# A change to a kernel

A Trainium2 kernel in raw Bass. Each change is traced through the code before it is run; then its result is given, and at the end why.

## The inputs

From the reference program:

~~~python
kernel_name = 'mk_gnn_resnorm_d1_gnn_r64_507f1e'
_drawn_inputs = setup_inputs
def setup_inputs(seed: int=0):
    np.random.seed(seed)
    _w = jnp.asarray
    def _rec_inputs():
        import jax
        import jax.numpy as jnp
        _gk = jax.random.key(seed)
        x = -0.0003713 + 1 * jax.random.normal(jax.random.fold_in(_gk, 1), (50000, 256), jnp.float32)
        src = jax.random.randint(jax.random.fold_in(_gk, 2), (12500,), 0, 50000, jnp.int32)
        dst = jnp.minimum((50000 * jax.random.uniform(jax.random.fold_in(_gk, 3), (12500,)) ** 2.0).astype(jnp.int32), 49999)
        _o = jnp.argsort(dst, stable=True)
        src = src[_o]
        dst = dst[_o]
        edge_type_8 = jax.random.randint(jax.random.fold_in(_gk, 12), (12500,), 0, 8, jnp.int32)
        return (x, src, dst, edge_type_8)
    x, src, dst, edge_type_8 = _rec_inputs()
    def _L0_gnn_setup():
        import jax, jax.numpy as jnp
        import numpy as np
        N_NODES = 50000
        N_EDGES = 12500
        IN_FEAT = 256
        OUT_FEAT = 256
        NUM_RELS = 8
        ALPHA = 0.5
        key = jax.random.key(seed)
        k1, k2, k3, k4, k5, k6 = jax.random.split(key, 6)
        x = jax.random.normal(k1, (N_NODES, IN_FEAT), dtype=jnp.float32)
        edge_index = jax.random.randint(k2, (2, N_EDGES), 0, N_NODES, dtype=jnp.int64)
        edge_type = jax.random.randint(k3, (N_EDGES,), 0, NUM_RELS, dtype=jnp.int64)
        gain = float(np.sqrt(2.0))
        lim_w = gain * float(np.sqrt(6.0 / (IN_FEAT + OUT_FEAT)))
        weight = jax.random.uniform(k4, (NUM_RELS, IN_FEAT, OUT_FEAT), dtype=jnp.float32, minval=-lim_w, maxval=lim_w)
        loop_weight = jax.random.uniform(k5, (IN_FEAT, OUT_FEAT), dtype=jnp.float32, minval=-lim_w, maxval=lim_w)
        h_bias = jnp.zeros((OUT_FEAT,), dtype=jnp.float32)
        return {'edge_index': edge_index, 'x': x, 'edge_type': edge_type, 'weight': weight, 'h_bias': h_bias, 'loop_weight': loop_weight}
    _L0_gnn_all = _L0_gnn_setup()
    _L0_gnn_in = {k: v for k, v in _L0_gnn_all.items() if k in ('weight', 'h_bias', 'loop_weight')}
    del _L0_gnn_all
    return {'x': x, 'src': src, 'dst': dst, 'edge_type_8': edge_type_8, 'L0_gnn_weight': _L0_gnn_in['weight'], 'L0_gnn_h_bias': _L0_gnn_in['h_bias'], 'L0_gnn_loop_weight': _L0_gnn_in['loop_weight']}
def setup_inputs(seed=0):
    import zlib
    import numpy as np
    out = dict(_drawn_inputs(seed))
    spreads = {'L0_gnn_h_bias': (0.0, 0.1)}
    factors = {}
    for name, (base, spread) in spreads.items():
        noise = np.random.default_rng([zlib.crc32(name.encode()), seed]).standard_normal(out[name].shape)
        drawn = base * np.exp(spread * noise) if base else spread * noise
        out[name] = jnp.asarray(drawn.astype(out[name].dtype))
    for name, factor in factors.items():
        out[name] = (out[name] * factor).astype(out[name].dtype)
    return out
~~~

## The kernel

This version passes the check below. Parts that the changes do not touch are left out, as marked.

~~~python
from contextlib import ExitStack
import numpy as np
import concourse.bass as bass
from concourse import mybir
ALU = mybir.AluOpType
ACT = mybir.ActivationFunctionType
F32 = mybir.dt.float32
F32R = mybir.dt.float32r
I32 = mybir.dt.int32
AX_X = mybir.AxisListType.X
P = 128
SKIP = 1 << 20
EPS = 1e-5
RUN = P - 1
XT_RING = 2
Y_RING = 4
BLOCK_RING = 4
LATE = 3
ROWS_RING = 4
FIX_RING = 8
FIRST = 8
DENSE = 4
class Phase:
    def __init__(self, kinds, n, before):
        self.kinds, self.n, self.size = kinds, n, len(kinds)
        self.before = dict(before)
    def after(self):
        return {k: v + self.n * self.kinds.count(k) for k, v in self.before.items()}
class Pair:
    def __init__(self, phases, at, s, j):
        self.phases, self.at, self.s, self.j = phases, at, s, j
        self.phase = phases[at]
        self.kind = self.phase.kinds[j]
        self.looped = not isinstance(s, int)
    def count(self, kinds):
        ph = self.phase
        fixed = sum(ph.before[k] + ph.kinds[:self.j].count(k) for k in kinds)
        per = sum(ph.kinds.count(k) for k in kinds)
        return self.s * per + fixed
    def fixed(self, kinds):
        ph = self.phase
        mine = sum(ph.before[k] + ph.kinds[:self.j].count(k) for k in kinds)
        return mine if self.looped else mine + self.s * sum(ph.kinds.count(k) for k in kinds)
    def turns(self, kinds, ring):
        ph = self.phase
        per = sum(ph.kinds.count(k) for k in kinds)
        if self.looped:
            assert per % ring == 0, (ph.kinds, kinds, ring)
            return self.s * (per // ring) + self.fixed(kinds) // ring
        return self.fixed(kinds) // ring
    def ahead(self, d):
        if self.looped:
            k = self.j + d
            step, j = k // self.phase.size, k % self.phase.size
            return Pair(self.phases, self.at, self.s + step if step else self.s, j)
        at, k = self.at, self.s * self.phase.size + self.j + d
        while k < 0:
            at -= 1
            if at < 0:
                return None
            k += self.phases[at].n * self.phases[at].size
        while k >= self.phases[at].n * self.phases[at].size:
            k -= self.phases[at].n * self.phases[at].size
            at += 1
            if at == len(self.phases):
                return None
        return Pair(self.phases, at, k // self.phases[at].size, k % self.phases[at].size)
def nth(p, kind, n):
    way = 1 if n > 0 else -1
    d = 0
    while n:
        d += way
        q = p.ahead(d)
        if q is None:
            return None
        if q.kind == kind:
            n -= way
    return q
def walk(eng, phases, step):
    for at, ph in enumerate(phases):
        peel = ph.n < 4
        def once(s):
            for j in range(ph.size):
                step(Pair(phases, at, s, j))
# ... lines 85 to 92 left out
def past(eng, sem):
    eng.sem_inc(sem, 1)
def wait(eng, sem, value):
    if isinstance(value, int) and value <= 0:
        return
    eng.wait_ge(sem, value)
def gnn_layernorm_kernel(nc, x, src, dst, rel, weight, bias, loop_weight, out):
    N, D = x.shape
    E = src.shape[0]
    R = weight.shape[0]
    KT = D // P
    C = float(np.float32(0.5) ** np.float32(0.5))
    EC = -(-E // P)
    EROWS, EREST = E // EC, E % EC
    MT = (E + R * (P - 1)) // P
    MPAIRS = -(-MT // 2)
    MTP = 2 * MPAIRS
    FT = -(-E // RUN)
    FPAIRS = -(-FT // 2)
    FTP = 2 * FPAIRS
    BROWS = 4 * P
    BLOCKS = N // BROWS
    LEFT = N - BLOCKS * BROWS
    assert 2 * P < LEFT < 3 * P and KT == 2 and FTP * RUN >= E
    REST = LEFT - 2 * P
    MAIN = 2 * BLOCKS + 2
    first, dense = FIRST, DENSE
    thin = MPAIRS // 8 - dense
    mix_rest = MPAIRS % 8
    fix_rest = FPAIRS % 8
    pause = MAIN - 8 * first - 8 * dense - 16 * thin - 2 * mix_rest - FPAIRS
    assert pause >= 4
    phases, before = [], {"m": 0, "g": 0, "f": 0}
    for kinds, n in (("m" * 8, first), ("gm" * 8, dense), ("gmm" * 8, thin), ("gmm" * mix_rest, 1), ("m" * pause, 1),
                     ("fm" * 8, FPAIRS // 8), ("m" * fix_rest + "f" * fix_rest, 1)):
        if kinds and n:
            phases.append(Phase(kinds, n, before))
            before = phases[-1].after()
    assert before == {"m": MAIN, "g": MPAIRS, "f": FPAIRS}
    FIX_FROM = MAIN - FPAIRS
    BEHIND = 4
    EARLY = FPAIRS - 3
    def written(fixed_main):
        return fixed_main // 2 - 3
    EARLY_ROW, EARLY_STEP = BROWS * written(FIX_FROM + BEHIND) - 3 * BROWS // 4, BROWS // 4
    assert all(EARLY_ROW + EARLY_STEP * i <= BROWS * written(FIX_FROM + i // 2 + BEHIND) for i in range(2 * EARLY))
    SORT_PER = 7
    assert EC % (2 * SORT_PER) == 0
    WINDOWS = 10
    CHUNKS = FTP // WINDOWS
    assert CHUNKS * WINDOWS == FTP and CHUNKS % 2 == 0 and WINDOWS <= 4 * BLOCK_RING
    UNIT = 8
    UNITS = -(-FTP // UNIT)
    KEYS = 1 + UNITS * UNIT * RUN + 1
    MROWS = FTP * RUN + 1
    grouped = nc.dram_tensor("grouped", (P * MTP, 2), I32).ap()
    message_rows = nc.dram_tensor("message_rows", (MROWS, D), F32).ap()
    padded_dst = nc.dram_tensor("padded_dst", (KEYS,), I32).ap()
    with ExitStack() as ctx:
        def sb(name, shape, dt):
            return ctx.enter_context(nc.sbuf_tensor(name, shape, dt))
        def sem(name):
            return ctx.enter_context(nc.semaphore(name))
# ... lines 156 to 158 left out
        w_main = sb("w_main", [P, KT * D], F32)
# ... lines 160 to 163 left out
        xt_high = sb("xt_high", [P, Y_RING, 2 * D], F32R)
        xt_low = sb("xt_low", [P, Y_RING, 2 * D], F32R)
        xt_full = sb("xt_full", [P, Y_RING, 2 * D], F32)
        gathered = sb("gathered", [P, 2 * ROWS_RING, D], F32)
        message_out = sb("message_out", [P, 4, D], F32)
        message_in = sb("message_in", [P, 8, D], F32)
        keys = sb("keys", [P, 2, UNIT * RUN], I32)
        same = sb("same", [P, 4, P], F32)
        ident = sb("ident", [P, P], F32)
        bias_b = sb("bias_b", [P, D], F32)
        list_at = sb("list_at", [P, MTP, 2], I32)
        src_at, edge_at = list_at[:, :, 0], list_at[:, :, 1]
        fix_at = sb("fix_at", [P, FTP], I32)
        src_stage = sb("src_stage", [P, 16], I32)
# ... lines 178 to 202 left out
        at = [0]
        def scratch(n, dt=F32):
            a = work[:, at[0]:at[0] + n]
            at[0] += n
            assert at[0] <= work.shape[1]
            return a if dt == F32 else a.bitcast(dt)
# ... lines 209 to 212 left out
        count, total, prior, tiles_f, incl, start, offset, tot_f = (scratch(R) for _ in range(8))
# ... lines 214 to 217 left out
        upper, ones = scratch(P), scratch(P)
# ... lines 219 to 225 left out
        xt_ps = [ctx.enter_context(nc.psum_tensor(f"xt_ps{i}", [P, 2 * D], F32)) for i in range(XT_RING)]
        y_ps = [ctx.enter_context(nc.psum_tensor(f"y_ps{i}", [P, 2 * D], F32)) for i in range(Y_RING)]
        misc_ps = ctx.enter_context(nc.psum_tensor("misc_ps", [P, 512], F32))
# ... lines 229 to 236 left out
        counts_ready = sem("counts_ready")
        counts_summed = sem("counts_summed")
# ... lines 239 to 252 left out
        low_done = sem("low_done")
# ... lines 254 to 300 left out
        def block_rows(table, b):
            return table[bass.ds(b * BROWS, BROWS), :].rearrange("(p t) d -> p t d", t=4)
        def ln_group(p):
            n = p.fixed("mf")
            return p.turns("mf", 2), (n // 2) % 4, n % 2
        def y_tile(p, t):
            if p.kind == "f":
                return y_fix[:, p.fixed("f") % FIX_RING, t, :]
            m = p.fixed("m")
            return y_out[:, (m // 2) % BLOCK_RING, 2 * (m % 2) + t, :]
        def has_carry(p, t):
            return t == 0 or nth(p, "f", 1) is not None
        def sort_step(p):
            return p.count("m") if p.at == 0 and not p.looped and p.s == 0 else None
        def product_tile(p, t):
            q = p.fixed("mgf")
            if p.kind == "f":
                return y_ps[(q + 2 * t) % Y_RING][:, 0:D]
            return y_ps[q % Y_RING][:, t * D:(t + 1) * D]
# ... lines 320 to 322 left out
        def needs_repair(eng):
            eng.wait_ge(flag_ready, 1)
            return eng.value_load(repair_flag[0:1, 0:1], min_val=0, max_val=1 << 20) > 0
# ... lines 326 to 333 left out
            def load_block(b, slot):
                if isinstance(b, int) and b == BLOCKS:
                    sp.dma_start(x_in[:, slot, 0:2, :], x[b * BROWS:b * BROWS + 2 * P, :].rearrange("(p t) d -> p t d", t=2)).then_inc(x_loaded[slot], 16)
                    sp.dma_start(x_in[0:REST, slot, 2, :], x[N - REST:N, :]).then_inc(x_rest_loaded, 16)
                elif not isinstance(b, int) or b < BLOCKS:
                    sp.dma_start(x_in[:, slot, :, :], block_rows(x, b)).then_inc(x_loaded[slot], 16)
# ... lines 340 to 363 left out
            def load_keys(u, slot):
                sp.dma_start(keys[:, slot, :], padded_dst[bass.ds(u * (UNIT * RUN) + 1, UNIT * RUN)].partition_broadcast(P)).then_inc(keys_loaded[slot], 16)
            for u in range(2):
                load_keys(u, u)
            def load_messages(i, slot):
                for t in range(2):
                    sp.dma_start(message_in[:, 2 * slot + t, :], message_rows[bass.ds((i + t) * RUN, P), :]).then_inc(message_loaded[slot], 16)
            def step(p):
                if p.kind == "f":
                    slot = p.fixed("f") % 4
                    following = p.count("f") + 4
                    if p.looped or following < FPAIRS:
                        sp.wait_ge(product, p.count("mgf") + 1)
                        load_messages(following * 2, slot)
                    if slot == 3:
                        unit = p.turns("f", 4)
                        uslot = (p.fixed("f") // 4) % 2
                        if p.looped or unit + 2 < UNITS:
                            sp.wait_ge(same_built, (unit + 1) * UNIT)
                            load_keys(unit + 2, uslot)
                after_p = p.ahead(5)
                if not p.looped and after_p is not None and after_p.kind == "f" and after_p.count("f") == 0:
                    for i in range(2):
                        sp.wait_ge(scattered[i], 32 * ((MPAIRS + 1 - i) // 2))
                    for f in range(min(4, FPAIRS)):
                        load_messages(2 * f, f)
                if p.kind != "m" or p.fixed("m") % 2 == 0:
                    return
                b, slot = p.turns("m", 2), (p.fixed("m") // 2) % BLOCK_RING
                if p.looped or b + 4 <= BLOCKS:
                    sp.wait_ge(turned, p.count("mgf") + 1)
                    load_block(b + 4, slot)
                if p.looped or b >= LATE:
                    store_block(b - LATE, (slot - LATE) % BLOCK_RING, nth(p, "m", -2 * LATE))
            def store_block(b, slot, ends):
                sp.wait_ge(normed, ends.count("mf") + 1)
                if isinstance(b, int) and b == BLOCKS:
                    sp.dma_start(out[b * BROWS:b * BROWS + 2 * P, :].rearrange("(p t) d -> p t d", t=2), y_out[:, slot, 0:2, :]).then_inc(stored[slot], 16)
                    sp.dma_start(out[N - REST:N, :], y_out[0:REST, slot, 2, :]).then_inc(rest_stored, 16)
                else:
                    sp.dma_start(block_rows(out, b), y_out[:, slot, :, :]).then_inc(stored[slot], 16)
# ... lines 405 to 425 left out
        def _(pool):
# ... lines 427 to 448 left out
            def gather(at_list, column, slot, t):
                nc.gpsimd.indirect_dma_start(gathered[:, 2 * slot + t, :], None, x,
                                             bass.IndirectOffsetOnAxis(ap=at_list[:, column:column + 1], axis=0),
                                             bounds_check=N - 1, oob_is_err=False).then_inc(rows_gathered[slot], 16)
# ... lines 453 to 482 left out
            def write_fixes(at_list, column, slot, t):
                nc.gpsimd.indirect_dma_start(out, bass.IndirectOffsetOnAxis(ap=at_list[:, column:column + 1], axis=0),
                                             y_fix[:, slot, t, :], None,
                                             bounds_check=N - 1, oob_is_err=False).then_inc(fix_scattered[slot], 16)
            def stage(p, kind, width, to, of, lead):
                base = p.count(kind) * 2 + lead
                if not p.looped:
                    skipped, width = max(0, -base), min(width, of.shape[1] - base)
                    if skipped >= width:
                        pool.sem_inc(staged, 1)
                        return
                    base, to = base + skipped, to[:, skipped:width]
                    width -= skipped
                nc.gpsimd.tensor_copy(to, of[:, bass.ds(base, width)]).then_inc(staged, 1)
            def wait_stored(blocks, turns=0):
                for i in range(BLOCK_RING):
                    pool.wait_ge(stored[i], 16 * (turns + (blocks + BLOCK_RING - 1 - i) // BLOCK_RING))
            def step(p):
                if p.kind == "m":
                    return
                if p.kind == "g":
                    slot, out_slot = p.fixed("g") % ROWS_RING, p.fixed("g") % 2
                    column = 2 * (p.fixed("g") % 8)
                    if column % 8 == 0:
                        stage(p, "g", 8, src_stage[:, column:column + 8], src_at, 2 * ROWS_RING)
                        stage(p, "g", 8, edge_stage[:, column:column + 8], edge_at, 0)
                        pool.wait_ge(staged, 2 * p.turns("g", 4) + 3)
                        past(pool, pool_past)
                    pool.wait_ge(turned, p.count("mgf") + 1)
                    if p.looped or p.count("g") + ROWS_RING < MPAIRS:
                        past(pool, pool_past)
                        for t in range(2):
                            gather(src_stage, column + t, slot, t)
                    else:
                        f = p.count("g") + ROWS_RING - MPAIRS
                        nc.gpsimd.memset(gathered[0:1, 2 * slot:2 * slot + 2, :], 0.0).then_inc(corner_zero, 1)
                        pool.wait_ge(corner_zero, f + 2)
                        pool.wait_ge(fix_lists_ready, 2)
                        for t in range(2):
                            gather(fix_at, 2 * f + t, slot, t)
                    pool.wait_ge(message_moved, p.count("g") + 1)
                    past(pool, pool_past)
                    for t in range(2):
                        nc.gpsimd.indirect_dma_start(message_rows, bass.IndirectOffsetOnAxis(ap=edge_stage[:, column + t:column + t + 1], axis=0),
                                                     message_out[:, 2 * out_slot + t, :], None,
                                                     bounds_check=MROWS - 1, oob_is_err=False).then_inc(scattered[out_slot], 16)
                    return
                slot = (MPAIRS + p.fixed("f")) % ROWS_RING
                column = 2 * (p.fixed("f") % 8)
                if column % 8 == 0:
                    if p.looped or p.count("f") > FIX_RING:
                        pool.wait_ge(moved, nth(p, "f", -1).count("mf") + 1)
                        past(pool, pool_past)
                    stage(p, "f", 8, fix_src_stage[:, column:column + 8], fix_at, 2 * ROWS_RING)
                    stage(p, "f", 8, fix_out_stage[:, column:column + 8], fix_at, -2 * BEHIND)
                    pool.wait_ge(staged, (MPAIRS + 3) // 4 * 2 + 2 * p.turns("f", 4) + 3)
                    past(pool, pool_past)
                if p.looped or p.count("f") + ROWS_RING < FPAIRS:
                    pool.wait_ge(turned, p.count("mgf") + 1)
                    past(pool, pool_past)
                    for t in range(2):
                        gather(fix_src_stage, column + t, slot, t)
                if p.looped or 0 <= p.count("f") - BEHIND < EARLY:
                    behind = nth(p, "f", -BEHIND)
                    pool.wait_ge(normed, behind.count("mf") + 1)
                    blocks = written(p.fixed("m"))
                    wait_stored(blocks, p.s * (p.phase.kinds.count("m") // 2 // BLOCK_RING) if p.looped else 0)
                    past(pool, pool_past)
                    for t in range(2):
                        write_fixes(fix_out_stage, column + t, behind.fixed("f") % FIX_RING, t)
            walk(pool, phases, step)
            end = Pair(phases, len(phases) - 1, 0, phases[-1].size - 1)
            for f in range(FPAIRS - BEHIND, FPAIRS):
                if f < EARLY:
                    wait_stored(written(MAIN))
                elif f == max(EARLY, FPAIRS - BEHIND):
                    wait_stored(BLOCKS + 1)
                    pool.wait_ge(rest_stored, 16)
                pool.wait_ge(normed, (end if f == FPAIRS - 1 else nth(end, "f", f + 1 - FPAIRS)).count("mf") + 1)
                for t in range(2):
                    write_fixes(fix_at, 2 * f + t, f % FIX_RING, t)
            for i in range(FIX_RING):
                pool.wait_ge(fix_scattered[i], 32 * ((FPAIRS + FIX_RING - 1 - i) // FIX_RING))
            with pool.If(needs_repair(pool)):
                pool.sem_inc(repair_open, 1)
                with pool.Fori(0, FTP) as i:
                    pool.wait_ge(rows_ready, i + 1)
                    past(pool, pool_past)
                    nc.gpsimd.indirect_dma_start(gathered[:, 0, :], None, x, bass.IndirectOffsetOnAxis(ap=rows_i[:, 0:1], axis=0),
                                                 bounds_check=N - 1, oob_is_err=False).then_inc(repair_gathered, 16)
                    pool.wait_ge(repair_result, i + 1)
                    past(pool, pool_past)
                    nc.gpsimd.indirect_dma_start(out, bass.IndirectOffsetOnAxis(ap=rows_i[:, 0:1], axis=0), repair_y, None,
                                                 bounds_check=N - 1, oob_is_err=False).then_inc(repair_written, 16)
                    pool.wait_ge(repair_written, 16 * i + 16)
                    pool.sem_inc(repair_done, 1)
        @block.vector
        def _(dve):
            steps = [0]
            def link(ins):
                steps[0] += 1
                ins.then_inc(dve_step, 1)
                dve.wait_ge(dve_step, steps[0])
# ... lines 586 to 601 left out
            link(nc.vector.tensor_tensor(oh, rel_f.unsqueeze(1).broadcast_to([P, R, EC]), riota.unsqueeze(2).broadcast_to([P, R, EC]), ALU.is_equal))
            nc.vector.tensor_reduce(count[:, :], oh, AX_X, ALU.add).then_inc(counts_ready, 1)
            link(nc.vector.tensor_tensor_scan(running[:, :], onehot[:, :], onehot[:, :], 0.0, ALU.add, ALU.max))
            link(nc.vector.tensor_copy(prior[:, 1:R], rn[:, 0:R - 1, EC - 1]))
            dve.wait_ge(loop_in, 16)
            link(nc.vector.tensor_scalar(w_main[:, :], loop_raw[:, :], C, None, ALU.mult))
            for k in range(KT):
                d = w_main[:, k * D + k * P:k * D + k * P + P]
                link(nc.vector.tensor_tensor(d, d, ident[:, :], ALU.add))
            link(nc.vector.tensor_copy(w_high[:, :], w_main[:, :]))
            nc.vector.tensor_tensor(w_low[:, :], w_main[:, :], w_high[:, :].bitcast(F32), ALU.subtract).then_inc(w_ready, 1)
            def prepare(k):
                if k == 1:
                    dve.wait_ge(counts_summed, 1)
                    link(nc.vector.tensor_copy(total[:, :], misc_ps[:, R:2 * R]))
                    link(nc.vector.tensor_scalar(tot_f[:, :], total[:, :], float(P - 1), None, ALU.add))
                    link(nc.vector.tensor_copy(tot_i[:, :], tot_f[:, :]))
                    link(nc.vector.tensor_scalar(tiles_i[:, :], tot_i[:, :], 7, None, ALU.logical_shift_right))
                    link(nc.vector.tensor_copy(tiles_f[:, :], tiles_i[:, :]))
                    link(nc.vector.tensor_tensor_scan(incl[:, :], tiles_f[:, :], tiles_f[:, :], 0.0, ALU.add, ALU.max))
                    link(nc.vector.tensor_tensor(start[:, :], incl[:, :], tiles_f[:, :], ALU.subtract))
                    link(nc.vector.scalar_tensor_tensor(out=offset[:, :], in0=start[:, :], scalar=float(P), in1=prior[:, :], op0=ALU.mult, op1=ALU.subtract))
                    link(nc.vector.scalar_tensor_tensor(out=count[:, :], in0=offset[:, :], scalar=-1.0, in1=misc_ps[:, 0:R], op0=ALU.add, op1=ALU.add))
                    link(nc.vector.tensor_tensor(pl, rn, count.unsqueeze(2).broadcast_to([P, R, EC]), ALU.add))
                    link(nc.vector.tensor_tensor(rn, pl, oh, ALU.mult))
                    link(nc.vector.tensor_reduce(pos_f[:, :], running.rearrange("p (r c) -> p c r", r=R), AX_X, ALU.add))
                if k == 2:
                    link(nc.vector.tensor_copy(pos_i[:, :], pos_f[:, :]))
                    link(nc.vector.tensor_scalar(hi_i[:, :], pos_i[:, :], 7, None, ALU.logical_shift_right))
                    link(nc.vector.tensor_scalar(lo_i[:, :], pos_i[:, :], P - 1, None, ALU.bitwise_and))
                    link(nc.vector.tensor_copy(hi_f[:, :], hi_i[:, :]))
                    link(nc.vector.tensor_copy(lo_f[:, :], lo_i[:, :]))
                    link(nc.vector.scalar_tensor_tensor(out=place_f[:, :], in0=lo_f[:, :], scalar=float(MTP), in1=hi_f[:, :], op0=ALU.mult, op1=ALU.add))
                    nc.vector.tensor_tensor(place_i[:, :], place_f[:, :], dead[:, :], ALU.add).then_inc(places_ready, 1)
                if k == 3:
                    ge = rel_ge[0:1, :].rearrange("p (k r) -> p k r", r=R - 1)
                    link(nc.vector.tensor_tensor(ge, iota_f[0:1, 0:MTP].unsqueeze(2).broadcast_to([1, MTP, R - 1]),
                                                 start[0:1, 1:R].unsqueeze(1).broadcast_to([1, MTP, R - 1]), ALU.is_ge))
                    link(nc.vector.tensor_reduce(rel_n[0:1, :], ge, AX_X, ALU.add))
                    link(nc.vector.tensor_scalar(w_offset[:, :], rel_n[0:1, :], float(KT * D), None, ALU.mult))
                if k == 4:
                    dve.wait_ge(keys_in, 32)
                    link(nc.vector.tensor_copy(key_f[0:FTP, :], key_i[0:FTP, :]))
                    link(nc.vector.tensor_copy(next_f[0:FTP, :], next_i[0:FTP, :]))
                    link(nc.vector.tensor_tensor(key_eq[0:FTP, :], key_f[0:FTP, :], next_f[0:FTP, :], ALU.is_equal))
                    link(nc.vector.scalar_tensor_tensor(out=key_at[0:FTP, :], in0=key_eq[0:FTP, :], scalar=float(SKIP), in1=key_f[0:FTP, :], op0=ALU.mult, op1=ALU.add))
                    nc.vector.memset(key_at[0:FTP, 0:1], float(SKIP)).then_inc(keys_ready, 1)
                if k == 5:
                    dve.wait_ge(keys_ready, 1)
                    dve.wait_ge(bound_made, 3)
                    link(nc.vector.tensor_tensor(key_eq[0:FTP, :], key_f[0:FTP, :], next_f[0:FTP, :], ALU.is_gt))
                    link(nc.vector.scalar_tensor_tensor(out=key_eq[0:FTP, :], in0=next_f[0:FTP, :], scalar=0.0, in1=key_eq[0:FTP, :],
                                                        op0=ALU.is_ge, op1=ALU.mult))
                    link(nc.vector.tensor_scalar(next_f[0:FTP, :], key_at[0:FTP, :], early_bound[0:FTP, 0:1], None, ALU.is_ge))
                    link(nc.vector.scalar_tensor_tensor(out=next_f[0:FTP, :], in0=key_at[0:FTP, :], scalar=float(N), in1=next_f[0:FTP, :],
                                                        op0=ALU.is_lt, op1=ALU.mult))
                    link(nc.vector.tensor_tensor(next_f[0:FTP, :], next_f[0:FTP, :], key_eq[0:FTP, :], ALU.add))
                    nc.vector.tensor_reduce(disorder[0:FTP, :], next_f[0:FTP, :], AX_X, ALU.add).then_inc(disorder_ready, 1)
                if k == 7:
                    dve.wait_ge(keys_turned, 1)
                    link(nc.vector.tensor_scalar(disorder[:, :], misc_ps[:, 384:385], 0.5, float(SKIP), ALU.is_gt, ALU.mult))
                    nc.vector.tensor_copy(repair_flag[:, :], disorder[0:1, :]).then_inc(flag_ready, 1)
                    nc.vector.tensor_copy(row_key[:, :], misc_ps[:, 128:128 + FTP]).then_inc(fix_lists_ready, 1)
                    nc.vector.tensor_scalar(fix_at[:, :], misc_ps[:, 256:256 + FTP], disorder[:, 0:1], None, ALU.add).then_inc(fix_lists_ready, 1)
                    dve.wait_ge(fix_lists_ready, 2)
            def low(p):
                if p is None or p.kind != "m":
                    return
                slot = p.fixed("mgf") % Y_RING
                dve.wait_ge(copied, p.count("mgf") + 1)
                nc.vector.tensor_tensor(xt_low[:, slot, :], xt_ps[slot % XT_RING][:, :], xt_high[:, slot, :].bitcast(F32), ALU.subtract).then_inc(low_done, 1)
            def same_keys(p):
                if p is None or p.kind != "f":
                    return
                slot, unit_slot = p.fixed("f") % 4, (p.fixed("f") // 4) % 2
                if slot == 0:
                    dve.wait_ge(keys_loaded[unit_slot], 16 * (p.turns("f", 8) + 1))
                user = nth(p, "f", -2)
                if user is not None:
                    dve.wait_ge(product, user.count("mgf") + 1)
                for t in range(2):
                    key = row_key[:, bass.ds(p.count("f") * 2 + t, 1)]
                    k0 = (2 * slot + t) * RUN
                    to = same[:, 2 * (slot % 2) + t, :]
                    nc.vector.tensor_scalar(to[:, 1:P], keys[:, unit_slot, k0:k0 + RUN], key, None, ALU.is_equal).then_inc(same_built, 0 + 1)
                    nc.vector.tensor_scalar(to[:, 0:1], keys[:, unit_slot, k0 + RUN - 1:k0 + RUN], key, None, ALU.is_equal).then_inc(same_built, 1)
            def reciprocals(p):
                if p is None or p.kind == "g":
                    return
                g, slot, half = ln_group(p)
                if half == 0:
                    return
                dve.wait_ge(std_ready, g + 1)
                wait(dve, normed, (g - 3) * 2)
                nc.vector.reciprocal(rstd[:, slot, :], std[:, slot, :]).then_inc(rstd_ready, 1)
            def shifts(p):
                if p is None or p.kind == "g":
                    return
                g, slot, half = ln_group(p)
                if half == 0:
                    return
                dve.wait_ge(rstd_ready, g + 1)
                nc.vector.scalar_tensor_tensor(out=shift[:, slot, :], in0=mean_var[:, slot, :, 0], scalar=-1.0, in1=rstd[:, slot, :],
                                               op0=ALU.mult, op1=ALU.mult).then_inc(scale_ready, 1)
            def aggregate(p):
                if p is None or p.kind == "g":
                    return
                g, slot, half = ln_group(p)
                dve.wait_ge(stats_done, p.count("mf") * 2 + 2)
                past(dve, dve_past)
                for t in range(2):
                    nc.vector.bn_aggr(mean_var[:, slot, 2 * half + t, :], stats[:, slot, 2 * half + t, :]).then_inc(moments, 1)
# ... lines 714 to 716 left out
            def step(p):
                low(p.ahead(2))
                prepare(sort_step(p))
                same_keys(p.ahead(3))
                if sort_step(p) == 0:
                    dve.wait_ge(weights_in, 32)
                if p.kind != "g":
                    g, slot, half = ln_group(p)
                    q = p.fixed("mgf") % Y_RING
                    dve.wait_ge(product, p.count("mgf") + 1)
                    if p.kind == "m" and p.fixed("m") % 2 == 0:
                        m = p.fixed("m") // 2
                        wait(dve, stored[m % BLOCK_RING], 16 * p.turns("m", 2 * BLOCK_RING))
                    if p.kind == "f":
                        wait(dve, fix_scattered[p.fixed("f") % FIX_RING], 32 * p.turns("f", FIX_RING))
                    bias_2 = bias_b[:, :].unsqueeze(1).broadcast_to([P, 2, D])
                    if p.kind == "m":
                        m = p.fixed("m")
                        to = y_out[:, (m // 2) % BLOCK_RING, 2 * (m % 2):2 * (m % 2) + 2, :]
                        nc.vector.tensor_tensor(to, y_ps[q][:, :].rearrange("p (t d) -> p t d", t=2), bias_2, ALU.add).then_inc(moved, 1)
                    else:
                        for t in range(2):
                            if has_carry(p, t):
                                dve.wait_ge(carried, p.count("f") * 2 + t + 1)
                            last = nc.vector.tensor_tensor(y_tile(p, t), product_tile(p, t), bias_b[:, :], ALU.add)
                        last.then_inc(moved, 1)
                reciprocals(p.ahead(-2))
                aggregate(p.ahead(-1))
                shifts(p.ahead(-2))
                if p.kind != "g":
                    n = p.count("mf")
                    dve.wait_ge(moved, n + 1)
                    past(dve, dve_past)
                    for t in range(2):
                        nc.vector.bn_stats(stats[:, slot, 2 * half + t, :], y_tile(p, t)).then_inc(stats_done, 1)
# ... lines 752 to 756 left out
            with dve.If(needs_repair(dve)):
# ... lines 758 to 764 left out
                with dve.Fori(0, FTP) as i:
                    def then(ins, k):
                        ins.then_inc(repair_chain, 1)
                        dve.wait_ge(repair_chain, i * 9 + k)
                        past(dve, dve_past)
# ... lines 770 to 781 left out
                    with dve.Fori(0, CHUNKS // 2) as c:
                        for half in range(2):
                            dve.wait_ge(chunk_used, i * CHUNKS + c * 2 + half + 1)
                            past(dve, dve_past)
                            for k in range(WINDOWS):
                                last = nc.vector.tensor_scalar(masks[half][:, k, :], own_keys[:, :], edge_key[:, bass.ds((c * 2 + half) * WINDOWS + k, 1)], None, ALU.is_equal)
                            last.then_inc(masks_built, 1)
                    dve.wait_ge(masks_built, i * CHUNKS + CHUNKS)
                    dve.sem_inc(own_keys_used, 1)
# ... lines 791 to 803 left out
        def _(act):
            def copy_xt(p):
                if p is None:
                    return
                n, slot = p.count("mgf"), p.fixed("mgf") % Y_RING
                act.wait_ge(turned, n + 1)
                wait(act, product, n - Y_RING + 1)
                to = xt_high if p.kind == "m" else xt_full
                nc.scalar.activation(to[:, slot, :], xt_ps[slot % XT_RING][:, :], ACT.Copy).then_inc(copied, 1)
            def carry(p, t):
                if p is None or p.kind != "f":
                    return
                if not has_carry(p, t):
                    return
                nxt = p if t == 0 else nth(p, "f", 1)
                slot = nxt.fixed("f") % 4
                act.wait_ge(message_loaded[slot], 32 * (nxt.turns("f", 4) + 1))
                if t == 0:
                    act.wait_ge(tile_sum, p.count("f") + 1)
                else:
                    act.wait_ge(product, p.count("mgf") + 1)
                nc.scalar.activation(message_in[0:1, 2 * slot + 1 - t, :], product_tile(p, t)[0:1, :], ACT.Copy).then_inc(carried, 1)
            def move_message(p):
                if p is None or p.kind != "g":
                    return
                q, slot = p.fixed("mgf") % Y_RING, p.fixed("g") % 2
                act.wait_ge(product, p.count("mgf") + 1)
                wait(act, scattered[slot], 32 * p.turns("g", 2))
                nc.scalar.activation(message_out[:, 2 * slot:2 * slot + 2, :], y_ps[q][:, :].rearrange("p (t d) -> p t d", t=2),
                                     ACT.Copy, scale=C).then_inc(message_moved, 1)
            def deviation(p):
                if p is None or p.kind == "g":
                    return
                g, slot, half = ln_group(p)
                if half == 0:
                    return
                act.wait_ge(moments, (g + 1) * 4)
                nc.scalar.activation(std[:, slot, :], mean_var[:, slot, :, 1], ACT.Sqrt, bias=eps[:, 0:1]).then_inc(std_ready, 1)
            def norm(p, t):
                if p.kind == "g":
                    return
                g, slot, half = ln_group(p)
                if t == 0:
                    act.wait_ge(scale_ready, g + 1)
                i = 2 * half + t
                a = nc.scalar.activation(y_tile(p, t), y_tile(p, t), ACT.Identity, scale=rstd[:, slot, i:i + 1], bias=shift[:, slot, i:i + 1])
                if t == 1:
                    a.then_inc(normed, 1)
# ... lines 852 to 857 left out
            def step(p):
                copy_xt(p.ahead(6))
                deviation(p.ahead(2))
                carry(p.ahead(4), 0)
                norm(p, 0)
                carry(p.ahead(4), 1)
                move_message(p.ahead(4))
                norm(p, 1)
            walk(act, phases, step)
            with act.If(needs_repair(act)):
                act.wait_ge(repair_open, 1)
                with act.Fori(0, FTP) as i:
                    act.wait_ge(repair_turned, i + 1)
                    past(act, act_past)
                    nc.scalar.activation(xt_full[:, 0, 0:D], xt_ps[0][:, 0:D], ACT.Copy).then_inc(repair_copied, 1)
                    act.wait_ge(repair_var, i + 1)
                    past(act, act_past)
# ... lines 875 to 879 left out
        def _(pe):
            def turn(p):
                if p is None:
                    return
                n, q = p.count("mgf"), p.fixed("mgf")
                if p.kind == "m":
                    m = p.fixed("m")
                    slot = (m // 2) % BLOCK_RING
                    if m % 2 == 0:
                        pe.wait_ge(x_loaded[slot], 16 * (p.turns("m", 2 * BLOCK_RING) + 1))
                    elif not p.looped and p.count("m") == MAIN - 1:
                        pe.wait_ge(x_rest_loaded, 16)
                    rows = [x_in[:, slot, 2 * (m % 2) + t, :] for t in range(2)]
                else:
                    gf = p.fixed("gf")
                    pe.wait_ge(rows_gathered[gf % ROWS_RING], 32 * (p.turns("gf", ROWS_RING) + 1))
                    rows = [gathered[:, 2 * (gf % ROWS_RING) + t, :] for t in range(2)]
                before = p.ahead(-1)
                if before is not None:
                    wait(pe, copied, n - 1)
                    wait(pe, low_done, before.count("m"))
                for t in range(2):
                    for k in range(KT):
                        last = nc.tensor.transpose(xt_ps[q % XT_RING][:, t * D + k * P:t * D + (k + 1) * P], rows[t][:, k * P:(k + 1) * P], ident[:, :])
                last.then_inc(turned, 1)
            def multiply(p, offsets):
                n, q = p.count("mgf"), p.fixed("mgf") % Y_RING
                pe.wait_ge(copied, n + 1)
                if p.kind == "m":
                    pe.wait_ge(low_done, p.count("m") + 1)
                for d in (Y_RING, 2):
                    user = p.ahead(-d)
                    if user is None or (d == 2 and "f" not in (p.kind, user.kind)):
                        continue
                    if user.kind == "g":
                        pe.wait_ge(message_moved, user.count("g") + 1)
                    else:
                        pe.wait_ge(moved, user.count("mf") + 1)
                for t in range(2):
                    to = product_tile(p, t)
                    def part(xt, w, k, start, stop):
                        return nc.tensor.matmul(to, xt[:, q, t * D + k * P:t * D + (k + 1) * P], w, start=start, stop=stop)
                    for k in range(KT):
                        ws = slice(k * D, (k + 1) * D)
                        end = k == KT - 1
                        if p.kind == "m":
                            part(xt_high, w_low[:, ws], k, k == 0, False)
                            part(xt_low, w_high[:, ws], k, False, False)
                            last = part(xt_high, w_high[:, ws], k, False, end)
                        elif p.kind == "g":
                            last = part(xt_full, w_rel[:, bass.ds(offsets[t] + k * D, D)], k, k == 0, end)
                        else:
                            part(xt_full, w_main[:, ws], k, k == 0, False)
                    if p.kind == "f":
                        f = p.count("f")
                        slot = p.fixed("f") % 4
                        if t == 0:
                            pe.wait_ge(message_loaded[slot], 32 * (p.turns("f", 4) + 1))
                            pe.wait_ge(same_built, f * 4 + 4)
                        wait(pe, carried, f * 2 + t)
                        last = nc.tensor.matmul(to, same[:, 2 * (slot % 2) + t, :], message_in[:, 2 * slot + t, :], start=False, stop=True)
                        if t == 0:
                            last.then_inc(tile_sum, 1)
                last.then_inc(product, 1)
            pe.wait_ge(pool_consts, 12)
            first_pair = Pair(phases, 0, 0, 0)
            turn(first_pair)
            turn(first_pair.ahead(1))
            pe.wait_ge(w_ready, 1)
            def step(p):
                offsets = None
                if p.kind == "g":
                    n = p.count("g") * 2
                    offsets = [pe.value_load(w_offset[0:1, bass.ds(n + t, 1)], min_val=0, max_val=(R - 1) * KT * D) for t in range(2)]
                turn(p.ahead(2))
                multiply(p, offsets)
                if sort_step(p) == 0:
                    pe.wait_ge(counts_ready, 1)
                    nc.tensor.matmul(misc_ps[:, 0:R], upper[:, :], count[:, :], start=True, stop=True)
                    nc.tensor.matmul(misc_ps[:, R:2 * R], ones[:, :], count[:, :], start=True, stop=True).then_inc(counts_summed, 1)
                if sort_step(p) == 6:
                    pe.wait_ge(keys_ready, 1)
                    nc.tensor.transpose(misc_ps[:, 128:128 + FTP], key_f[0:FTP, :], ident[0:FTP, 0:FTP])
                    nc.tensor.transpose(misc_ps[:, 256:256 + FTP], key_at[0:FTP, :], ident[0:FTP, 0:FTP])
                    pe.wait_ge(disorder_ready, 1)
                    nc.tensor.matmul(misc_ps[:, 384:385], ones[0:FTP, :], disorder[0:FTP, :], start=True, stop=True).then_inc(keys_turned, 1)
            walk(pe, phases, step)
            with pe.If(needs_repair(pe)):
                pe.wait_ge(repair_open, 1)
                pe.sem_inc(chunk_used, 2)
                with pe.Fori(0, FTP) as i:
                    pe.wait_ge(repair_gathered, 16 * i + 16)
                    past(pe, pe_past)
                    for k in range(KT):
                        last = nc.tensor.transpose(xt_ps[0][:, k * P:(k + 1) * P], gathered[:, 0, k * P:(k + 1) * P], ident[:, :])
                    last.then_inc(repair_turned, 1)
                    pe.wait_ge(repair_copied, i + 1)
                    past(pe, pe_past)
# ... lines 978 to 980 left out
                    with pe.Fori(0, CHUNKS // 2) as c:
                        for half in range(2):
# ... lines 983 to 985 left out
                            for k in range(WINDOWS):
                                last = nc.tensor.matmul(to, masks[half][:, k, :], message_chunk[half][:, k, :], start=False, stop=False)
                            last.then_inc(chunk_used, 1)
                    nc.tensor.matmul(to, zero[:, 0:P], zero[:, 0:D], start=False, stop=True).then_inc(repair_product, 1)
_INS = ["x", "src", "dst", "edge_type_8", "L0_gnn_weight", "L0_gnn_h_bias", "L0_gnn_loop_weight"]
def kernel(**inputs):
# ... lines 992 to 995 left out
    for name in _INS:
        a = np.ascontiguousarray(inputs[name])
        arrays[f"in_{name}"] = a
        args.append(nc.dram_tensor(f"in_{name}", a.shape, mybir.dt.from_np(a.dtype), kind="ExternalInput").ap())
    args.append(nc.dram_tensor("out_rows", inputs["x"].shape, F32, kind="ExternalOutput").ap())
# ... lines 1001 to 1004 left out
~~~

## The check

Each version is built for the chip and then run in the instruction-level simulator with its race detector on. The run must end, and the outputs must be finite and agree with the reference within bounds. A version can fail by a data race, a semaphore race, a deadlock, NaN or inf, wrong values, a read of memory that it has not written, or a refusal by the build. The simulator fills memory that was never written with NaN and refuses most reads of bytes that still belong to an earlier tile.

## Change 1, to the kernel above

~~~diff
--- before.py
+++ after.py
@@ -19,6 +19,8 @@
 ROWS_RING = 4
 FIX_RING = 8
 FIRST = 8
+PLAIN = (2, 5, 7)
+TAIL = 4
 DENSE = 4
 class Phase:
     def __init__(self, kinds, n, before):
@@ -32,6 +34,7 @@
         self.phase = phases[at]
         self.kind = self.phase.kinds[j]
         self.looped = not isinstance(s, int)
+        self.plain = self.kind != "m" or (at == 0 and j in PLAIN)
     def count(self, kinds):
         ph = self.phase
         fixed = sum(ph.before[k] + ph.kinds[:self.j].count(k) for k in kinds)
@@ -119,12 +122,13 @@
     first, dense = FIRST, DENSE
     thin = MPAIRS // 8 - dense
     mix_rest = MPAIRS % 8
-    fix_rest = FPAIRS % 8
+    mixed = (FPAIRS - TAIL) // 8
+    fix_rest = FPAIRS - 8 * mixed - TAIL
     pause = MAIN - 8 * first - 8 * dense - 16 * thin - 2 * mix_rest - FPAIRS
     assert pause >= 4
     phases, before = [], {"m": 0, "g": 0, "f": 0}
     for kinds, n in (("m" * 8, first), ("gm" * 8, dense), ("gmm" * 8, thin), ("gmm" * mix_rest, 1), ("m" * pause, 1),
-                     ("fm" * 8, FPAIRS // 8), ("m" * fix_rest + "f" * fix_rest, 1)):
+                     ("fm" * 8, mixed), ("fm" * fix_rest + "m" * TAIL + "f" * TAIL, 1)):
         if kinds and n:
             phases.append(Phase(kinds, n, before))
             before = phases[-1].after()
@@ -667,6 +671,9 @@
             def low(p):
                 if p is None or p.kind != "m":
                     return
+                if p.plain:
+                    dve.sem_inc(low_done, 1)
+                    return
                 slot = p.fixed("mgf") % Y_RING
                 dve.wait_ge(copied, p.count("mgf") + 1)
                 nc.vector.tensor_tensor(xt_low[:, slot, :], xt_ps[slot % XT_RING][:, :], xt_high[:, slot, :].bitcast(F32), ALU.subtract).then_inc(low_done, 1)
@@ -808,7 +815,7 @@
                 n, slot = p.count("mgf"), p.fixed("mgf") % Y_RING
                 act.wait_ge(turned, n + 1)
                 wait(act, product, n - Y_RING + 1)
-                to = xt_high if p.kind == "m" else xt_full
+                to = xt_full if p.plain else xt_high
                 nc.scalar.activation(to[:, slot, :], xt_ps[slot % XT_RING][:, :], ACT.Copy).then_inc(copied, 1)
             def carry(p, t):
                 if p is None or p.kind != "f":
@@ -905,7 +912,7 @@
             def multiply(p, offsets):
                 n, q = p.count("mgf"), p.fixed("mgf") % Y_RING
                 pe.wait_ge(copied, n + 1)
-                if p.kind == "m":
+                if not p.plain:
                     pe.wait_ge(low_done, p.count("m") + 1)
                 for d in (Y_RING, 2):
                     user = p.ahead(-d)
@@ -922,10 +929,12 @@
                     for k in range(KT):
                         ws = slice(k * D, (k + 1) * D)
                         end = k == KT - 1
-                        if p.kind == "m":
+                        if not p.plain:
                             part(xt_high, w_low[:, ws], k, k == 0, False)
                             part(xt_low, w_high[:, ws], k, False, False)
                             last = part(xt_high, w_high[:, ws], k, False, end)
+                        elif p.kind == "m":
+                            last = part(xt_full, w_main[:, ws], k, k == 0, end)
                         elif p.kind == "g":
                             last = part(xt_full, w_rel[:, bass.ds(offsets[t] + k * D, D)], k, k == 0, end)
                         else:
~~~

### Trace

1. The diff in order.
 - New constants `PLAIN = (2, 5, 7)` and `TAIL = 4`.
 - `Pair.plain`: true for every g and f pair, and for m pairs at j 2, 5, 7 of phase 0.
 - `mixed = (FPAIRS - TAIL) // 8`, a new `fix_rest`, and new last two phases, which alters the order of m and f pairs.
 - `low`: a plain m pair does `dve.sem_inc(low_done, 1)` instead of the subtraction.
 - `copy_xt`: a plain pair is written to `xt_full` instead of `xt_high`.
 - `multiply`: the `low_done` wait only for non-plain pairs; a plain m pair uses `xt_full` with `w_main`.

2. Phase arithmetic. E=12500 and RUN=127 give FT=99, FPAIRS=50, FTP=100. N=50000 gives BLOCKS=97, LEFT=336, MAIN=196. Before the change the end was "fm"*8 six times, then "mm"+"ff". Now mixed=46//8=5 and fix_rest=50-40-4=6, so the end is "fm"*8 five times, then one phase of size 20: j0..j11 "fm" for f40..f45, j12..j15 m, j16..j19 f46..f49. The m and f totals stay 50 each, so the closing assertion on `before` holds. The looped phase still has 8 f and 8 m, so the ring divisions hold. The unlooped pairs have integer s.

3. Do plain pairs read written data? `xt_full` slot q is written by ACT, with `wait(act, product, n - Y_RING + 1)` protecting the slot's former reader. PE waits `copied` at n+1 before reading. `w_main` is written before the instruction that raises `w_ready`, and the first of `multiply` follows `pe.wait_ge(w_ready, 1)`. Both operands are F32, and `start` is k==0, `stop` is k==1. This access closes on `copied` and `w_ready`.

4. Is the bare increment of `low_done` ordered? For a non-plain pair the increment rides on the subtraction. For pair 2, `low(p.ahead(2))` opens DVE step 0 and does a bare `sem_inc`. The lines before `step` (714 to 716) are left out; they presumably issue `low` for pairs 0 and 1, since multiply(0) needs `low_done` 1. The Trainium skill's PSUM page says that a sequencer-only increment waits only for earlier instructions to be dispatched, not to complete. PE's wait for 2 in multiply(1) could then be met by low(0) and this increment while low(1) is in flight. For j5 and j7, `dve.wait_ge(moved, n + 1)` on a later DVE instruction lies in between; ScalarE and VectorE queues are strict FIFO by that page. So the exposure is at pair 2 of the first trip; it is a possible semaphore race that depends on the left-out prologue and on how `sem_inc` is carried. It stays open.

5. Do the store and scatter waits fit the new order? At f45, j10, `p.fixed("m")` is 191, so `written` is 92; block 91 is stored at the step of m=189, which is earlier. At f46, m is 196, `written` is 95, and block 94 is stored at m=195, j15, also earlier. SP's wait at m=195 is on `normed` of m=189. No cycle appears from these lines alone.

6. Does a run of four f pairs upset the lookaheads? `same_keys(p.ahead(3))` has `user = nth(p, "f", -2)` and `dve.wait_ge(product, user.count("mgf") + 1)`. In "fm" order the user lies four pairs before the pair, hence one before the DVE step. In the old ending f49's user was f47 in the previous phase, also behind. In the new one, f48 (j18) is prepared in DVE step j15 and its user is f46 (j16), one ahead; f49 (j19) is prepared in DVE step j16 and its user is f47 (j17), one ahead. Each needs a trace.

7. f48: DVE step j15 waits for product(j16). multiply(j16) needs at t=1 `wait(pe, carried, f * 2 + t)`, i.e. 93, made by carry(f46, 0) in ACT step j12. Before it, ACT step j11 has deviation(j13), which needs aggregate(j13) of DVE step j14, finished. ACT step j12 calls deviation(j14). The phase starts at 186+40=226 mf pairs, an even number, so even j has half 0 and this call returns. norm(j11) needs shifts(j11) in DVE step j13, finished. multiply(j16) also needs moved(j12) and moved(j14), both before DVE step j15. This one closes.

8. f49: DVE step j16 waits for product(j17) at the very start, before its own `moved` and before `aggregate(p.ahead(-1))`, which is aggregate(j15). multiply(j17), f47, t=1 waits `carried` >= 95. The count 95 is carry(f47, 0): each f gives 2f+1 at t=0 and, except the last f, 2f+2 at t=1. That carry is issued in ACT step j13, as `carry(p.ahead(4), 0)`.
 In the same ACT step, `deviation(p.ahead(2))` comes first, for j15. j15 is odd, half 1, so it runs `act.wait_ge(moments, (g + 1) * 4)`. Each pair adds 2 to `moments`, so the group j14, j15 needs aggregate(j15). That is issued in DVE step j16, behind the product wait.

9. Can any other increment break it? `moments` comes only from the `aggregate` shown, in order by pair; later pairs are later in the DVE program. `carried` comes only from `carry`, and later carries are behind ACT step j13. `product` counts come from PE's multiplies in order, so j17's count needs multiply(j17) itself. So the cycle is: DVE step j16 waits on PE multiply(j17), which waits on ACT's carry(f47, 0), which stands behind deviation(j15), which waits on DVE's aggregate(j15) later in step j16. `walk` is partly left out, yet this phase has n=1 and one order of 20 steps, so it cannot reorder them.

10. Weighing. The cycle in step 8 holds on every schedule and stops the run near the end. The bare `low_done` increment of step 4 is an earlier but only possible fault, resting in part on left-out lines; if the detector objects to it, a semaphore race would be reported first. The certain fault ranks first: the expected outcome is a deadlock in the tail of four consecutive f pairs.

Verdict before the run: it deadlocks (chance of passing: 4 in 100).

### Result

The version failed with a semaphore race.

~~~text
SemaphoreRace: PE (I-8517) waits for semaphore $131 low_done >= 1, which can be met by DVE (I-2942) (incremented it to 1) and also by DVE (I-2945) (incremented it to 3): on hardware the wait may pass after either.
~~~

## Trying a fix

Step 4 found it: I-2945 is the bare `low_done` increment to 3, and I-2942 the counted increment to 1 for PE's I-8517. The bare increment needs a wait on all earlier ones. Step 8's separate cycle through `same_keys` needs a lookahead shorter by one pair.

~~~diff
--- before.py
+++ after.py
@@ -673,4 +673,5 @@
                     return
                 if p.plain:
+                    wait(dve, low_done, p.count("m"))
                     dve.sem_inc(low_done, 1)
                     return
@@ -725,5 +726,5 @@
                 low(p.ahead(2))
                 prepare(sort_step(p))
-                same_keys(p.ahead(3))
+                same_keys(p.ahead(2))
                 if sort_step(p) == 0:
                     dve.wait_ge(weights_in, 32)
~~~

The wait orders each bare increment after every increment that PE's smaller waits count, and totals stay the same. With lookahead 2, f49's masks are built in DVE step j17, after `aggregate` of j15, so the wait on `product` of j17 no longer blocks `deviation`. PE needs the masks only at j19. The remaining risk is in left-out epilogues that depend on the new tail order. Chance of passing: 83 in 100.

The patched version passed the check.

The pass bears out the ordering of the bare increment; it was not run on a chip. The patch cures the race; the plain pair's subtraction stays dropped. It gives up some lead: DVE waits for earlier subtractions before the increment, and masks are built one pair later. No run tested the `same_keys` hunk alone or reached the cycle. That I-2945 is pair 2's increment is likely, resting on left-out lines 714 to 716.

## Why change 1 failed

The Trainium skill's PSUM page decides it: a semaphore operation on the sequencer waits only until earlier instructions are dispatched. Before the change, every increment rode on a subtraction in VectorE's strict FIFO. A chip could be harmed (not run): the product could read unfinished `xt_low`, or the transposes could write the `xt_ps` bank that the subtraction is reading.

The trace in hindsight. Step 4 left the matter "open" as a "possible semaphore race". It tried only the wait for 2, with `low(1)` in flight, and missed two waits for 1 in PE step 0: `wait(pe, low_done, before.count("m"))` in the turn of pair 2, and `pe.wait_ge(low_done, p.count("m") + 1)` in `multiply` of pair 0. The message does not say which of them it reports.

Step 10 then ranked the race below the tail cycle, which "holds on every schedule", because it was "only possible" and rested in part on left-out lines. A check that asks whether another increment can meet a wait needs no unlucky schedule, and this wait comes at the start of the run, the cycle near its end. The printed `sem_inc` beside `.then_inc(low_done, 1)` was enough to rank the race first, though lines 714 to 716, which presumably issue the first two subtractions, are left out.

The cycle of steps 8 and 9 recounts correctly, but no run reached it. The patched version does not have it: DVE waits for product(j17) in step j17, after `aggregate` of j15 has been issued in step j16.

To carry over. When an engine instruction that carried a semaphore increment is replaced by a bare increment on the same semaphore, test every wait from the lowest value up against the bare one landing before earlier instructions complete. The wait is safe if the bare increment is ordered after the wait itself, or after the increments that the wait counts; the patch uses the second order. Rank such a race by where its wait stands in the run, not by how unlikely the timing looks.
